# A change to a kernel

A Trainium2 kernel in raw Bass. Each change is traced through the code before it is run; then its result is given, and at the end why.

## The inputs

The reference program's inputs, by name, type and shape:

~~~text
x: float32 [2, 512, 128]
ctx_1024: float32 [2, 32, 128]
mask_BxSxS2_bf0: bool [2, 512, 32]
mask_BxS2_bf0: bool [2, 32]
mask_Bx1xSxS2_if1: int32 [2, 1, 512, 32]
L0_attn_qkv_w: float32 [384, 128]
L0_attn_qkv_b: float32 [384]
L0_attn_proj_w: float32 [128, 128]
L0_attn_proj_b: float32 [128]
L0_xattn_Wq: float32 [128, 128]
L0_xattn_bq: float32 [128]
L0_xattn_Wk: float32 [128, 128]
L0_xattn_bk: float32 [128]
L0_xattn_Wv: float32 [128, 128]
L0_xattn_bv: float32 [128]
L0_xattn_Wo: float32 [128, 128]
L0_xattn_bo: float32 [128]
L0_ffn_w1: float32 [512, 128]
L0_ffn_b1: float32 [512]
L0_ffn_w2: float32 [128, 512]
L0_ffn_b2: float32 [128]
L1_attn_Wq: float32 [128, 128]
L1_attn_Wk: float32 [128, 128]
L1_attn_Wv: float32 [128, 128]
L1_attn_Wo: float32 [128, 128]
L1_attn_bo: float32 [128]
L1_xattn_Wv: float32 [128, 128]
L1_xattn_Wk: float32 [128, 128]
L1_xattn_Wq: float32 [128, 128]
L1_xattn_Wo: float32 [128, 128]
L1_xattn_bo: float32 [128]
L1_ffn_W1: float32 [512, 128]
L1_ffn_b1: float32 [512]
L1_ffn_W2: float32 [128, 512]
L1_ffn_b2: float32 [128]
~~~

## The kernel

This version passes the check below. Parts that the changes do not touch are left out, as marked.

~~~python
from contextlib import ExitStack
import numpy as np
import concourse.bass as bass
from concourse import mybir
from concourse.alu_op_type import AluOpType as ALU
F32 = mybir.dt.float32
BF16 = mybir.dt.bfloat16
U8 = mybir.dt.uint8
I32 = mybir.dt.int32
ACT = mybir.ActivationFunctionType
AX = mybir.AxisListType
RMAX = bass.bass_isa.ReduceOp.max
RADD = bass.bass_isa.ReduceOp.add
B, S, D, H, S2, F = 2, 512, 128, 16, 32, 512
HD = D // H
P = 128
NT = B * S // P
TB = S // P
T = B * S
FC = F // P
SCALE = 1.0 / float(np.sqrt(HD))
ATTN = {0: 0, 1: 1, 3: 2, 4: 3}
TILED = {0: 0, 1: 1, 4: 2}
OUT_W = {0: "proj", 1: "xo0", 3: "ao", 4: "xo1"}
LAG = 4
ROUND = 1.5 * 2.0 ** 23
NEG = -1e30
W_AT = {}
_c = 0
for _n, _w in (("qkv", 384), ("proj", D), ("xq0", D), ("xk0", D), ("xv0", D), ("xo0", D), ("aq", D), ("ak", D),
               ("av", D), ("ao", D), ("xq1", D), ("xk1", D), ("xv1", D), ("xo1", D)):
    W_AT[_n] = (_c, _c + _w)
    _c += _w
W_COLS = _c
C_AT = {"bq": 0, "bk": 1, "xbq": 2, "xbk": 3, "b1": 4}
C_COLS = 4 + FC
R_AT = {}
_c = 0
for _n, _w in (("qkv_b", 384), ("xbv", D), ("res0", D), ("res1", D), ("res2", D), ("res3", D), ("res4", D), ("res5", D), ("g_b1", F)):
    R_AT[_n] = (_c, _c + _w)
    _c += _w
R_COLS = _c
K_AT = {}
_c = 0
for _n, _w in (("ident", P), ("headblk", P), ("head16", H), ("pairmask", 2), ("causal", P), ("causalT", P),
               ("blkK", H * S2), ("blkV", 4 * (D + H)), ("rep", H * S2)):
    K_AT[_n] = (_c, _c + _w)
    _c += _w
K_COLS = _c
K_FIRST = K_AT["causal"][0]
QKV_W = 3 * D
def constants():
    k = np.zeros((P, K_COLS), np.float32)
    p = np.arange(P)
    def put(name, a):
        k[:, K_AT[name][0]:K_AT[name][1]] = a.reshape(P, -1)
    put("ident", np.eye(P))
    put("headblk", (p[:, None] // HD == p[None, :] // HD))
    put("head16", (p[:, None] // HD == np.arange(H)[None, :]))
    put("pairmask", (p[:, None] // HD % 2 == np.arange(2)[None, :])
        & ((p[:, None] < 16 * PRODUCTS) | ((p[:, None] // 16 == PRODUCTS) & (p[:, None] % HD < 3))))
    put("causal", np.where(p[None, :] > p[:, None], NEG, 0.0))
    put("causalT", np.where(p[:, None] > p[None, :], NEG, 0.0))
    hk = np.arange(H * S2)
    put("blkK", (p[:, None] // HD == hk[None, :] // S2))
    v = np.zeros((P, 4, D + H))
    for j in range(4):
        v[:, j, :D] = (p[None, :] // HD == 4 * j + p[:, None] // S2)
        v[:, j, D:] = (np.arange(H)[None, :] == 4 * j + p[:, None] // S2)
    put("blkV", v)
    put("rep", np.where(p[:, None] < S2, p[:, None] == hk[None, :] % S2, 0.0))
    return k
PRODUCTS = 6
K_STACKS = ((0, 3), (3, 2), (5, 1))
K_READS = len(K_STACKS)
PAIRS = H // 2
ROWS1 = 16 * PRODUCTS
ROWS2 = ROWS1 + 16
COL1 = {3: 0, 2: 512, 0: 896, 1: 1024}
COL2 = {0: 0, 1: 512, 3: 896, 2: 1024}
HEADW = 1280
NH = B * H
QUAD = 4
EW = 32
LEAD = 5
def build(nc, x, xT, wT, cols, rows, consts, ctxT, w1, w2, g1, g2, m0, m1, out):
    ctx = ExitStack()
    with ctx:
        def sb(name, shape, dt=F32):
            return ctx.enter_context(nc.sbuf_tensor(name, shape, dt))
        names = {}
        def sem(name):
            if name not in names:
                names[name] = ctx.enter_context(nc.semaphore(name))
            return names[name]
        ps = ctx.enter_context(nc.psum_tensor("ps", [P, 8, 512], F32))
        bounceQ = nc.dram_tensor("bounceQ", (B, PRODUCTS * P, S), BF16, kind="Internal").ap()
        bounceK = nc.dram_tensor("bounceK", (B, 3 * P, S), BF16, kind="Internal").ap()
        def bank(n):
            return ps[:, n, :]
        W = sb("W", [P, W_COLS])
        C = sb("C", [P, C_COLS])
        R = sb("R", [P, R_COLS])
        K = sb("K", [P, K_COLS])
        XTQ = sb("XTQ", [P, 3 * T])
        XT = [XTQ[:, i * T:(i + 1) * T] for i in range(2)]
        QT = XTQ[:, 2 * T:3 * T]
        PE_ = XTQ[:, 0:2 * HEADW].rearrange("p (a n) -> p a n", a=2)
        X = [sb(f"X{i}", [P, NT, D]) for i in range(2)]
        XB = sb("XB", [P, NT, D])
        RES = sb("RES", [P, NT, D])
        rest = RES[:, :, :].rearrange("p (a t) d -> p a (t d)", a=2)
        stats = sb("stats", [P, NT, 6])
        mv = sb("mv", [P, NT, 2])
        rstd = sb("rstd", [P, NT])
        half = sb("half", [P, NT])
        varp = sb("varp", [P, NT])
        nmean = sb("nmean", [P, NT])
        nbias = sb("nbias", [P, NT])
        ATT = sb("ATT", [P, NT, D])
        ATTT = sb("ATTT", [P, T])
        identB = sb("identB", [P, P], BF16)
        causalB = sb("causalB", [P, P], BF16)
        causalTB = sb("causalTB", [P, P], BF16)
        repB = sb("repB", [S2, H * S2], BF16)
        eps1 = sb("eps1", [P, 1])
        HH = sb("HH", [P, FC * T])
        QKV = HH[:, 0:NT * 3 * D].rearrange("p (t c) -> p t c", t=NT)
        KS = HH[:, :].bitcast(BF16).rearrange("p (h n) -> p h n", h=PAIRS)
        scratch = sb("scratch", [P, 3 * T])
        KT, QE, KE = (scratch[:, i * T:(i + 1) * T] for i in range(3))
        SS = scratch[:, 0:T].rearrange("p (a h k) -> p a h k", a=2, h=H)
        PP = scratch[:, T:2 * T].rearrange("p (a n) -> p a n", a=2)
        PT = scratch[:, 2 * T:3 * T].rearrange("p (a n) -> p a n", a=2)
        parts = scratch[:, :].bitcast(BF16).rearrange("p (a c n) -> p a c n", a=2, c=3)
        QC, KC = parts[:, 0], parts[:, 1]
        KUall = [sb(f"KU{u}", [P, PAIRS * T], BF16) for u in range(2)]
        KU = [a[:, :].rearrange("p (h n) -> p h n", h=PAIRS) for a in KUall]
        HQ = KUall[0][:, 0:FC * T]
        XQ = KUall[0][:, 4 * T:5 * T]
        XQT = KUall[0][:, 5 * T:6 * T]
        xqf = KUall[0][:, 6 * T:8 * T].bitcast(F32)
        WNAMES = ("w1n", "w2n", "g1n", "g2n")
        WN = {n: KUall[1][:, 2 * F * i:2 * F * (i + 1)].bitcast(F32) for i, n in enumerate(WNAMES)}
        WQ = {n: KUall[1][:, F * (8 + i):F * (9 + i)] for i, n in enumerate(WNAMES)}
# ... lines 146 to 159 left out
        CT = sb("CT", [P, B * S2])
        CR = sb("CR", [P, B, 4, S2])
        xk = sb("xk", [P, 2, B * S2])
        KB = sb("KB", [P, 2, B, H, S2])
        VB = sb("VB", [P, 2, B, 4, D + H])
# ... lines 165 to 171 left out
        MB = sb("MB", [S2, 2, T], BF16)
# ... lines 173 to 175 left out
        VA = sb("VA", [P, NT, H, EW])
        QS = sb("QS", [P, PAIRS, T], BF16)
        negm = sb("negm", [P, NT, H])
        nrest = sb("nrest", [P, TB, QUAD])
        NS = sb("NS", [P, NT, H, HD], BF16)
        OT = sb("OT", [P, S])
        rz = sb("rz", [P, 2, TB, QUAD])
        WQT = {n: sb(n + "t", [P, F], BF16) for n in WN}
# ... lines 184 to 190 left out
        HQT = sb("HQT", [P, 2, F], BF16)
# ... lines 192 to 199 left out
        def w(name):
            return W[:, W_AT[name][0]:W_AT[name][1]]
        def row(name):
            return R[:, R_AT[name][0]:R_AT[name][1]]
        def k(name):
            return K[:, K_AT[name][0]:K_AT[name][1]]
        def tile(t, n=P):
            return slice(t * n, (t + 1) * n)
        def batch(b):
            return slice(b * TB, (b + 1) * TB)
        def heads(a):
            return a.unsqueeze(2).to_broadcast([P, a.shape[1], HD])
        def split(a, n):
            return a.rearrange("p (a b) -> p a b", b=n)
        block = ctx.enter_context(nc.Block())
        @block.sync
        def _(sp):
# ... lines 217 to 228 left out
            for n, a in (("w1n", w1), ("w2n", w2), ("g1n", g1), ("g2n", g2)):
                src = a.rearrange("(j p) d -> p j d", p=P) if a.shape[0] == F else a
                dst = split(WN[n][:, :], D) if a.shape[0] == F else WN[n][:, :]
                sp.dma_start(dst, src).then_inc(sem(n + "_loaded"), 16)
            sp.wait_ge(sem("ks_ones"), 1)
            for b in range(B):
                sl = slice(b * S, (b + 1) * S)
                first = 0
                for part, signal in enumerate(("q_high", "q_middle", "q_split")):
                    sp.wait_ge(sem(signal), b + 1)
                    times = 3 - part
# ... lines 240 to 258 left out
        def _(pool):
            chain = [0]
            def step(ins):
                chain[0] += 1
                ins.then_inc(sem("pool_step"), 1)
                pool.wait_ge(sem("pool_step"), chain[0])
# ... lines 265 to 270 left out
            pool.wait_ge(sem("consts0_loaded"), 16)
            nc.gpsimd.tensor_copy(identB[:, :], k("ident")).then_inc(sem("identB_ready"), 1)
            pool.wait_ge(sem("ctx_loaded"), 16)
            for b in range(B):
                last = nc.gpsimd.tensor_copy(CR[:, b, :, :], CT[:, tile(b, S2)].unsqueeze(1).to_broadcast([P, 4, S2]))
            last.then_inc(sem("ctxrep_ready"), 1)
            pool.wait_ge(sem("consts_loaded"), 16)
            nc.gpsimd.tensor_copy(causalB[:, :], k("causal"))
            nc.gpsimd.tensor_copy(causalTB[:, :], k("causalT")).then_inc(sem("causal_ready"), 1)
            nc.gpsimd.tensor_copy(repB[:, :], k("rep")[0:S2, :]).then_inc(sem("rep_ready"), 1)
# ... lines 281 to 313 left out
            def integers(n, g, scales, ternary):
                for j in range(scales):
                    sl = slice(j * F // scales, (j + 1) * F // scales)
                    last = nc.gpsimd.tensor_scalar(wtmp[:, sl], WN[g][:, sl], winv[:, n + j:n + j + 1], ROUND, ALU.mult, ALU.add)
                step(last)
                if ternary:
                    step(nc.gpsimd.tensor_scalar(wtmp[:, :], wtmp[:, :], ROUND + 1.0, ROUND - 1.0, ALU.min, ALU.max))
                nc.gpsimd.tensor_scalar(WQ[g][:, :], wtmp[:, :], ROUND, None, ALU.subtract).then_inc(sem(g + "_quantised"), 1)
                pool.wait_ge(sem(g + "_quantised"), 1)
# ... lines 323 to 326 left out
            for n, g, scales in ((0, "w1n", FC), (FC, "w2n", 1)):
                pool.wait_ge(sem(g + "_scaled"), 1)
                integers(n, g, scales, False)
            ln_pool(0)
            pool.wait_ge(sem("g1n_scaled"), 1)
            integers(5, "g1n", 1, True)
            pool.wait_ge(sem("g2n_scaled"), 1)
            integers(6, "g2n", 1, True)
            ln_pool(1)
            pool.wait_ge(sem("xmax_ready"), 1)
# ... lines 337 to 342 left out
        def _(act):
            def ln_apply(l):
                act.wait_ge(sem("ln_rstd"), B * l + 1)
                for t in range(TB):
                    last = nc.scalar.activation(X[(l + 1) % 2][:, t, :], RES[:, t, :], ACT.Identity,
                                                bias=nbias[:, t:t + 1], scale=rstd[:, t:t + 1])
                last.then_inc(sem("ln_applied0"), 1)
            def weights_copy(first):
                for n in (first, first + 1):
                    act.wait_ge(sem("wT_psum"), n + 1)
                    nc.scalar.copy(WQT[WNAMES[n]][:, :], bank(n).bitcast(BF16)[:, 0:F]).then_inc(sem("wT_ready"), 1)
            def xt_copy(l, b):
                act.wait_ge(sem("xT_psum"), B * (l - 1) + b + 1)
                nc.scalar.copy(XT[l % 2][:, b * S:(b + 1) * S], bank(4 + b)).then_inc(sem("xT_ready"), 1)
            def att_copy(l, b):
                act.wait_ge(sem("attT_psum"), B * ATTN[l] + b + 1)
                nc.scalar.copy(ATTT[:, b * S:(b + 1) * S], bank(4 + b)).then_inc(sem("attT_ready"), 1)
            def cross(l, n):
                for b in range(B):
                    xt_copy(l, b)
                    act.wait_ge(sem("xq_psum"), B * n + b + 1)
                    nc.scalar.activation(QT[:, b * S:(b + 1) * S], bank(4 + b), ACT.Identity,
                                         bias=C[:, 2:3] if n == 0 else 0.0).then_inc(sem("xq_ready"), 1)
                for t in range(NT):
                    act.wait_ge(sem("xs_shifted"), NT * n + t + 1)
# ... lines 368 to 392 left out
            for n in range(2):
                act.wait_ge(sem("xk_psum"), 2)
                nc.scalar.activation(xk[:, n, :], ps[:, 7, n * 64:n * 64 + 64], ACT.Identity,
                                     bias=C[:, 3:4] if n == 0 else 0.0).then_inc(sem("xk_ready"), 1)
            act.wait_ge(sem("eps_set"), 1)
            for b in range(B):
# ... lines 399 to 417 left out
            for b in range(B):
                sl = slice(b * S, (b + 1) * S)
                xt_copy(3, b)
                for n, (name, C3) in enumerate((("q", QC), ("k", KC))):
                    act.wait_ge(sem(f"a{name}_psum"), b + 1)
                    nc.scalar.copy(C3[:, 0, sl], bank(2 * n + b)).then_inc(sem(f"{name}_high"), 1)
                for n, (name, C3) in enumerate((("q", QC), ("k", KC))):
                    act.wait_ge(sem(f"{name}_rest"), b + 1)
                    nc.scalar.copy(C3[:, 1, sl], rest[:, n, :]).then_inc(sem(f"{name}_middle"), 1)
            for n in range(LEAD - 1, NH + LEAD + 1):
                c = n - LEAD
                g = (c + 1) // QUAD
                if (c + 1) % QUAD == 0 and g < NH // QUAD:
                    act.wait_ge(sem("negm_psum"), g + 1)
                    r = g * QUAD % H // 2
# ... lines 433 to 436 left out
                if 0 <= c < NH:
# ... lines 438 to 440 left out
                    nc.scalar.activation(PE_[:, c % 2, :], ps[:, 3:6, :].rearrange("p a b -> p (a b)")[:, 0:HEADW],
                                         ACT.Exp, scale=SCALE).then_inc(sem("aexp_ready"), 1)
                if c >= QUAD and c % QUAD == 0:
                    g = c // QUAD - 1
                    act.wait_ge(sem("pv_done"), c)
# ... lines 446 to 467 left out
        def _(dve):
            chain = [0]
            def step(ins):
                chain[0] += 1
                ins.then_inc(sem("dve_step"), 1)
                dve.wait_ge(sem("dve_step"), chain[0])
# ... lines 474 to 491 left out
            def attn_residual(l, order):
                def residual(b):
                    dve.wait_ge(sem("y_psum"), B * l + b + 1)
                    dve.wait_ge(sem("xb_ready"), B * order + b + 1)
                    step(nc.vector.tensor_tensor(RES[:, batch(b), :], split(bank(4 + b), D), XB[:, batch(b), :], ALU.add))
                return residual
            def cross(l, n):
                for t in range(NT + 3):
                    if t < NT:
                        dve.wait_ge(sem("xs_psum"), NT * n + t + 1)
                        s3 = split(bank(t % 2), S2)
                        step(nc.vector.tensor_reduce(xmax[:, t, :], s3, AX.X, ALU.max))
                        if t >= 2:
                            dve.wait_ge(sem("xp_ready"), NT * n + t - 1)
# ... lines 506 to 517 left out
            def int8_scales(n, by_chunk, at):
                dve.wait_ge(sem(n + "_loaded"), 16)
                c = FC if by_chunk else 1
                step(nc.vector.tensor_reduce(wam[:, at:at + c], split(WN[n][:, :], F // c), AX.X, ALU.max,
                                             apply_absolute_value=True))
                step(nc.vector.tensor_scalar(ws[:, at:at + c], wam[:, at:at + c], 1e-8, 1.0 / 127.0, ALU.max, ALU.mult))
                nc.vector.reciprocal(winv[:, at:at + c], ws[:, at:at + c]).then_inc(sem(n + "_scaled"), 1)
            def ternary_sums():
                for n, g in enumerate(("g1n", "g2n")):
                    dve.wait_ge(sem(g + "_loaded"), 16)
                    nc.vector.tensor_reduce(gsum[:, n:n + 1], WN[g][:, :], AX.X, ALU.add, apply_absolute_value=True
                                            ).then_inc(sem("gabs_ready"), 1)
            def ternary_scales():
                for n, g in enumerate(("g1n", "g2n")):
                    dve.wait_ge(sem("gall_ready"), n + 1)
                    step(nc.vector.tensor_scalar(ws[:, 5 + n:6 + n], gall[:, n:n + 1], 1.0 / (F * D), 1e-5, ALU.mult, ALU.max))
                    nc.vector.reciprocal(winv[:, 5 + n:6 + n], ws[:, 5 + n:6 + n]).then_inc(sem(g + "_scaled"), 1)
            def block_keys():
                dve.wait_ge(sem("consts_loaded"), 16)
                for n in range(2):
                    dve.wait_ge(sem("xk_ready"), n + 1)
                    for b in range(B):
                        last = nc.vector.tensor_tensor(KB[:, n, b, :, :], split(k("blkK"), S2),
                                                       xk[:, n, tile(b, S2)].unsqueeze(1).to_broadcast([P, H, S2]), ALU.mult)
                    last.then_inc(sem("kb_ready"), 1)
            def block_values(n):
                dve.wait_ge(sem("rows_loaded"), 16)
                for b in range(B):
                    dve.wait_ge(sem("xv_psum"), 2 * B)
                    src = ps[:, 6, tile(2 * n + b)]
                    if n == 0:
                        step(nc.vector.tensor_tensor(vrow[:, b, :], src, row("xbv"), ALU.add))
                    else:
                        step(nc.vector.tensor_copy(vrow[:, b, :], src))
                    blk = split(k("blkV"), D + H)
# ... lines 553 to 574 left out
            for b in range(B):
                dve.wait_ge(sem("sum_psum"), b + 1)
                for a in range(2):
                    step(nc.vector.tensor_tensor(wcon[:, b, a, :], ps[:, 2 + b, tile(a, H)], k("head16"), ALU.mult))
                    step(nc.vector.tensor_reduce(sums[:, b, a:a + 1], wcon[:, b, a, :], AX.X, ALU.add))
                    step(nc.vector.tensor_scalar(sums[:, b, a:a + 1], sums[:, b, a:a + 1], 1e-6, None, ALU.add))
                    last = nc.vector.tensor_scalar(wcon[:, b, a, :], k("head16"), sums[:, b, a:a + 1], None, ALU.mult)
# ... lines 582 to 587 left out
            for b in range(B):
                dve.wait_ge(sem("con_psum"), b + 1)
                step(nc.vector.tensor_scalar(alloc_in[:, b, :], ps[:, 2 + b, 0:TB * H], 1e-6, 1.0, ALU.add, ALU.min))
                nc.vector.tensor_scalar(alloc_in[:, b, :], alloc_in[:, b, :], -1.0, None, ALU.max).then_inc(sem("con_clipped"), 1)
            for b in range(B):
                dve.wait_ge(sem("comp_ready"), b + 1)
# ... lines 594 to 596 left out
                last.then_inc(sem("vcomp_ready"), 1)
            int8_scales("w1n", True, 0)
            int8_scales("w2n", False, FC)
            for b in range(B):
                dve.wait_ge(sem("kv_psum"), b + 1)
# ... lines 602 to 618 left out
            dve.wait_ge(sem("ln_applied1"), 2)
            step(nc.vector.tensor_reduce(fs[:, 0:1], X[0][:, :, :], AX.XY, ALU.max))
            nc.vector.tensor_copy(fs[:, 2:3], fs[:, 0:1]).then_inc(sem("xmax_ready"), 1)
            dve.wait_ge(sem("xall_ready"), 1)
            step(nc.vector.tensor_scalar(fs[:, 4:5], fall[:, 0:1], 1e-8, 1.0 / 255.0, ALU.max, ALU.mult))
            step(nc.vector.reciprocal(fs[:, 5:6], fs[:, 4:5]))
            dve.wait_ge(sem("xT_ready"), B * 1 + 2)
            step(nc.vector.tensor_scalar(xqf[:, :], XT[0][:, :], fs[:, 5:6], 0.0, ALU.mult, ALU.max))
            nc.vector.tensor_scalar(XQT[:, :], xqf[:, :], ROUND, ROUND, ALU.add, ALU.subtract).then_inc(sem("xint_ready"), 1)
            step(nc.vector.tensor_scalar(sc1[:, :], ws[:, 0:FC], fs[:, 4:5], None, ALU.mult))
# ... lines 629 to 632 left out
            for n in range(FC * B):
                j, b = n // B, n % B
                dve.wait_ge(sem("fh_ready"), n + 1)
                last = nc.vector.tensor_reduce(hmax[:, n:n + 1], HH[:, j * T + b * S:j * T + (b + 1) * S], AX.X, ALU.max)
            step(last)
            step(nc.vector.tensor_reduce(fs[:, 1:2], hmax[:, :], AX.X, ALU.max))
            nc.vector.tensor_copy(fs[:, 3:4], fs[:, 1:2]).then_inc(sem("hmax_ready"), 1)
            dve.wait_ge(sem("hall_ready"), 1)
            step(nc.vector.tensor_scalar(fs[:, 6:7], fall[:, 1:2], 1e-8, 1.0 / 255.0, ALU.max, ALU.mult))
            step(nc.vector.reciprocal(fs[:, 7:8], fs[:, 6:7]))
            for b in range(B):
                for j in range(FC):
                    sl = slice(j * T + b * S, j * T + (b + 1) * S)
                    last = nc.vector.tensor_scalar(HH[:, sl], HH[:, sl], fs[:, 7:8], ROUND, ALU.mult, ALU.add)
                step(last)
                for j in range(FC):
                    sl = slice(j * T + b * S, j * T + (b + 1) * S)
                    last = nc.vector.tensor_scalar(HQ[:, sl], HH[:, sl], ROUND, 255.0, ALU.subtract, ALU.min)
                last.then_inc(sem("hq_ready"), 1)
            dve.wait_ge(sem("srow_psum"), 1)
            step(nc.vector.tensor_scalar(srow[:, :], ps[:, 4, 0:D], fs[:, 6:7], None, ALU.mult))
            step(nc.vector.reciprocal(irow[:, :], srow[:, :]))
            step(nc.vector.tensor_tensor(brow[:, :], row("res2"), irow[:, :], ALU.mult))
            step(nc.vector.tensor_scalar(brow[:, :], brow[:, :], ROUND, ROUND, ALU.add, ALU.subtract))
            step(nc.vector.tensor_tensor(brow[:, :], brow[:, :], srow[:, :], ALU.mult))
            step(nc.vector.tensor_tensor(XB[:, :, :], X[0][:, :, :], brow[:, :].unsqueeze(1).to_broadcast([P, NT, D]), ALU.add))
            def ffn_residual(b):
                dve.wait_ge(sem("y_psum"), B * 2 + b + 1)
                step(nc.vector.tensor_tensor(RES[:, batch(b), :], split(bank(6 + b), D),
                                             srow[:, :].unsqueeze(1).to_broadcast([P, TB, D]), ALU.mult))
                step(nc.vector.tensor_tensor(RES[:, batch(b), :], RES[:, batch(b), :], XB[:, batch(b), :], ALU.add))
            layer_norm(2, ffn_residual)
            for b in range(B):
                sl = slice(b * S, (b + 1) * S)
                for n, (name, C3) in enumerate((("q", QC), ("k", KC))):
                    dve.wait_ge(sem(f"{name}_high"), b + 1)
                    if b:
                        dve.wait_ge(sem(f"{name}_split"), b)
                    else:
                        dve.wait_ge(sem("ln_applied1"), 3)
                    nc.vector.tensor_tensor(rest[:, n, :], bank(2 * n + b), C3[:, 0, sl], ALU.subtract
                                            ).then_inc(sem(f"{name}_rest"), 1)
                for n, (name, C3) in enumerate((("q", QC), ("k", KC))):
                    dve.wait_ge(sem(f"{name}_middle"), b + 1)
                    dve.wait_ge(sem(f"{name}_rest"), b + 1)
                    nc.vector.tensor_tensor(C3[:, 2, sl], rest[:, n, :], C3[:, 1, sl], ALU.subtract
                                            ).then_inc(sem(f"{name}_split"), 1)
            for b in range(B):
                dve.wait_ge(sem("av_psum"), b + 1)
                nc.vector.tensor_copy(VA[:, b * TB:(b + 1) * TB, :, 0:HD].rearrange("p t h d -> p (t h) d"),
                                      split(bank(6 + b), HD)).then_inc(sem("va_ready"), 1)
            def mask_keys(chunk):
                b, r = chunk // (PAIRS // 2), 2 * (chunk % (PAIRS // 2))
                sl = slice(b * S, (b + 1) * S)
                dve.wait_ge(sem(f"k_stacked{b}"), 16 * K_READS)
                if chunk == 0:
                    dve.wait_ge(sem("ks_ones"), 1)
                for u in range(2):
                    last = nc.vector.tensor_scalar(KU[u][:, r:r + 2, sl], KS[:, r:r + 2, sl], k("pairmask")[:, u:u + 1], None,
                                                   ALU.mult)
                last.then_inc(sem("ku_ready"), 1)
            def head_maxima(n):
                b, h = n // H, n % H
                dve.wait_ge(sem("s_psum"), n + 1)
                at = 3 * (n % 2) if n < LEAD else 0
                flat = ps[:, at:at + 3, :].rearrange("p a b -> p (a b)")
                for i in range(TB):
                    last = nc.vector.tensor_reduce(negm[:, b * TB + i, h:h + 1], flat[:, COL1[i]:COL1[i] + P * (i + 1)],
                                                   AX.X, ALU.max, negate=True)
                last.then_inc(sem("max_ready"), 1)
            def split_maxima(g):
                dve.wait_ge(sem("max_ready"), QUAD * (g + 1))
                b, h = g * QUAD // H, g * QUAD % H
                m = negm[:, b * TB:(b + 1) * TB, h:h + QUAD]
                high, middle, low = (NS[:, b * TB:(b + 1) * TB, h:h + QUAD, c] for c in range(3))
                step(nc.vector.tensor_copy(high, m))
                step(nc.vector.tensor_tensor(nrest[:, :, :], m, high, ALU.subtract))
                step(nc.vector.tensor_copy(middle, nrest[:, :, :]))
                nc.vector.tensor_tensor(low, nrest[:, :, :], middle, ALU.subtract).then_inc(sem("ns_ready"), 1)
            def normalise(g):
                dve.wait_ge(sem("oT_psum"), g + 1)
                b, h = g * QUAD // H, g * QUAD % H
                o = bank(6 + g % 2).rearrange("p (t j e) -> p t j e", t=TB, j=QUAD)
                step(nc.vector.reciprocal(rz[:, g % 2, :, :], o[:, :, :, HD]))
                for t in range(TB):
                    last = nc.vector.tensor_tensor(split(ATT[:, b * TB + t, h * HD:(h + QUAD) * HD], HD), o[:, t, :, 0:HD],
                                                   heads(rz[:, g % 2, t, :]), ALU.mult)
                last.then_inc(sem("quad_ready"), 1)
            dve.wait_ge(sem("ns_cleared"), 1)
            for chunk in range(2):
                mask_keys(chunk)
            for n in range(NH + LEAD + 3):
                if n < NH:
                    head_maxima(n)
                    if n % QUAD == QUAD - 1:
                        split_maxima(n // QUAD)
                    if n % 2 == 0 and 2 + n // 2 < PAIRS:
                        mask_keys(2 + n // 2)
                if n >= LEAD + 2 and (n - LEAD - 2) % QUAD == QUAD - 1:
                    normalise((n - LEAD - 2) // QUAD)
            layer_norm(3, attn_residual(3, 2))
            cross(4, 1)
            layer_norm(4, attn_residual(4, 3))
            dve.wait_ge(sem("ln_applied0"), 5)
            dve.wait_ge(sem("ln_applied1"), 5)
            step(nc.vector.tensor_reduce(tsc[:, 0, :], X[1][:, :, :], AX.X, ALU.max, apply_absolute_value=True))
            step(nc.vector.tensor_scalar(tsc[:, 0, :], tsc[:, 0, :], 1e-5, 1.0 / 127.0, ALU.max, ALU.mult))
            step(nc.vector.reciprocal(tsc[:, 1, :], tsc[:, 0, :]))
            step(nc.vector.tensor_scalar(tsc[:, 0, :], tsc[:, 0, :], ws[:, 5:6], None, ALU.mult))
            for t in range(NT):
                last = nc.vector.tensor_scalar(xqf[:, tile(t)], X[1][:, t, :], tsc[:, 1, t:t + 1], ROUND, ALU.mult, ALU.add)
            step(last)
            nc.vector.tensor_scalar(XQ[:, :], xqf[:, :], ROUND, 127.0, ALU.subtract, ALU.min).then_inc(sem("gx_ready"), 1)
            for pair in range(NT // 2 + 1):
                if pair < NT // 2:
                    for t in (2 * pair, 2 * pair + 1):
                        dve.wait_ge(sem("gh_psum"), t + 1)
                        nc.vector.scalar_tensor_tensor(HH[:, t * F:(t + 1) * F], bank(t % 4), tsc[:, 0, t:t + 1], row("g_b1"),
                                                       ALU.mult, ALU.add).then_inc(sem("gh_biased"), 1)
                if pair >= 1:
                    u = 2 * (pair - 1)
                    dve.wait_ge(sem("gh_ready"), u + 2)
                    hh = HH[:, u * F:(u + 2) * F]
                    step(nc.vector.tensor_reduce(tsc[:, 2, u:u + 2], split(hh, F), AX.X, ALU.max, apply_absolute_value=True))
                    step(nc.vector.tensor_scalar(tsc[:, 2, u:u + 2], tsc[:, 2, u:u + 2], 1e-5, 1.0 / 127.0, ALU.max, ALU.mult))
                    step(nc.vector.reciprocal(tsc[:, 3, u:u + 2], tsc[:, 2, u:u + 2]))
                    for v in (u, u + 1):
# ... lines 760 to 765 left out
            def ternary_residual(b):
                dve.wait_ge(sem("gy_psum"), TB * (b + 1))
                dve.wait_ge(sem("xb_ready"), B * 4 + b + 1)
                for t in range(b * TB, (b + 1) * TB):
                    last = nc.vector.scalar_tensor_tensor(RES[:, t, :], ps[:, 6 + b, tile(t % TB)], tsc[:, 2, t:t + 1],
                                                          XB[:, t, :], ALU.mult, ALU.add)
                step(last)
            layer_norm(5, ternary_residual)
        @block.tensor
        def _(pe):
            mm = nc.tensor.matmul
            def project(dst, name, src, b):
                return mm(dst, w(name), src[:, b * S:(b + 1) * S], start=True, stop=True)
            def transpose_att(l, b):
                if l == 3:
                    pe.wait_ge(sem("quad_ready"), H // QUAD * (b + 1))
                else:
                    pe.wait_ge(sem("att_ready"), NT * TILED[l] + TB * (b + 1))
                for i in range(TB):
                    last = nc.tensor.transpose(bank(4 + b)[:, tile(i)], ATT[:, b * TB + i, :], k("ident"))
                last.then_inc(sem("attT_psum"), 1)
            def project_out(l, b):
                pe.wait_ge(sem("attT_ready"), B * ATTN[l] + b + 1)
                for i in range(TB):
                    last = mm(bank(4 + b)[:, tile(i)], ATTT[:, tile(b * TB + i)], w(OUT_W[l]), start=True, stop=True)
                last.then_inc(sem("y_psum"), 1)
            def attention_tail(l):
                for b in range(B):
                    transpose_att(l, b)
                for b in range(B):
                    project_out(l, b)
            def transpose_x(l, b):
                pe.wait_ge(sem(f"ln_applied{b}"), l)
                for i in range(TB):
                    last = nc.tensor.transpose(bank(4 + b)[:, tile(i)], X[l % 2][:, b * TB + i, :], k("ident"))
                last.then_inc(sem("xT_psum"), 1)
            def queries(l, n, b):
                transpose_x(l, b)
                pe.wait_ge(sem("xT_ready"), B * (l - 1) + b + 1)
                project(bank(4 + b), f"xq{n}", XT[l % 2], b).then_inc(sem("xq_psum"), 1)
            def cross(l, n):
                queries(l, n, 0)
                pe.wait_ge(sem("xq_ready"), B * n + 1)
                for t in range(NT + 2):
                    if t < NT:
                        if t >= 2:
                            pe.wait_ge(sem("xs_shifted"), NT * n + t - 1)
                        mm(bank(t % 2), QT[:, tile(t)], KB[:, n, t // TB, :, :].rearrange("p h k -> p (h k)"),
                           start=True, stop=False)
                        mm(bank(t % 2), MB[:, n, tile(t)], repB[:, :], start=False, stop=True).then_inc(sem("xs_psum"), 1)
                    if t == 0:
                        queries(l, n, 1)
# ... lines 818 to 831 left out
                    if t >= 2:
# ... lines 833 to 836 left out
                        for j in range(4):
                            last = mm(bank(6 + u % 2)[:, 0:D + H], PT[:, u % 2, tile(j)], VB[:, n, u // TB, j, :],
                                      start=(j == 0), stop=(j == 3))
                        last.then_inc(sem("xo_psum"), 1)
# ... lines 841 to 844 left out
            for b in range(B):
                mm(bank(2 * b), w("qkv")[:, 0:D], XT[0][:, b * S:(b + 1) * S], start=True, stop=True)
                mm(bank(2 * b + 1), w("qkv")[:, D:2 * D], XT[0][:, b * S:(b + 1) * S], start=True, stop=True
                   ).then_inc(sem("fq_psum"), 1)
            for t in range(NT):
                if t >= 4:
                    pe.wait_ge(sem("qkv_biased"), t - 3)
                mm(ps[:, 4 + t % 4, 0:3 * D], XT[0][:, tile(t)], w("qkv"), start=True, stop=True).then_inc(sem("qkv_psum"), 1)
            pe.wait_ge(sem("fqk_ready"), 2)
            for b in range(B):
                pe.wait_ge(sem("wden_ready"), b + 1)
                for a, src in enumerate((QE, KE)):
                    for i in range(TB):
                        last = mm(ps[:, b, (a * TB + i) * H:(a * TB + i + 1) * H], src[:, tile(b * TB + i)], wden[:, b, a, :],
                                  start=True, stop=True)
                last.then_inc(sem("den_psum"), 1)
            pe.wait_ge(sem("qkv_biased"), NT)
            pe.wait_ge(sem("w_loaded"), 16)
            pe.wait_ge(sem("ctx_loaded"), 16)
            for n in range(2):
                mm(ps[:, 7, n * 64:n * 64 + 64], w(f"xk{n}"), CT[:, :], start=True, stop=True).then_inc(sem("xk_psum"), 1)
            pe.wait_ge(sem("ctxrep_ready"), 1)
            for n in range(2):
                for b in range(B):
                    mm(ps[:, 6, tile(2 * n + b)], CR[:, b, :, :].rearrange("p a k -> p (a k)"), w(f"xv{n}"),
                       start=True, stop=True).then_inc(sem("xv_psum"), 1)
            for b in range(B):
                pe.wait_ge(sem("den_ready"), b + 1)
                pe.wait_ge(sem("fqk_tok"), b + 1)
                for a, (lo, d) in enumerate(((D, 1), (0, 0))):
                    for i in range(TB):
                        last = mm(ps[:, 2 + b, tile(a, H)], QKV[:, b * TB + i, lo:lo + D], den[:, b, d, tile(i, H)],
                                  start=(i == 0), stop=(i == TB - 1))
                last.then_inc(sem("sum_psum"), 1)
            pe.wait_ge(sem("den_ready"), 2)
            for b in range(B):
                pe.wait_ge(sem("wcon_ready"), b + 1)
                for a, src in enumerate((QE, KE)):
                    for i in range(TB):
                        last = mm(ps[:, (b, 2 + b)[a], tile(i, H)], src[:, tile(b * TB + i)], wcon[:, b, a, :], start=True, stop=True)
                last.then_inc(sem("con_psum"), 1)
            pe.wait_ge(sem("qkv_biased"), NT)
            pe.wait_ge(sem("ones_set"), 1)
            for b in range(B):
                pe.wait_ge(sem("vcomp_ready"), b + 1)
                for i in range(TB):
                    mm(ps[:, 4 + b, 0:D], QKV[:, b * TB + i, D:2 * D], QKV[:, b * TB + i, 2 * D:3 * D],
                       start=(i == 0), stop=(i == TB - 1))
                for i in range(TB):
                    last = mm(ps[:, 4 + b, D:D + H], ones[:, :], comp[:, b, tile(i, H)], start=(i == 0), stop=(i == TB - 1))
                last.then_inc(sem("kv_psum"), 1)
            pe.wait_ge(sem("alloc_ready"), 2)
            for b in range(B):
                pe.wait_ge(sem("kvm_ready"), b + 1)
                for i in range(TB):
                    last = mm(bank(b)[:, tile(i)], QT[:, tile(b * TB + i)], kvm[:, b, :], start=True, stop=True)
                last.then_inc(sem("fo_psum"), 1)
            attention_tail(0)
            pe.wait_ge(sem("kb_ready"), 2)
            pe.wait_ge(sem("vb_ready"), 2 * B)
            pe.wait_ge(sem("masks_ready"), 1)
            cross(1, 0)
            pe.wait_ge(sem("identB_ready"), 1)
            for n, g in enumerate(("w1n", "w2n", "g1n", "g2n")):
                pe.wait_ge(sem(g + "_quantised"), 1)
                for j in range(FC):
                    last = nc.tensor.transpose(bank(n).bitcast(BF16)[:, tile(j)], WQ[g][:, tile(j)], identB[:, :])
                last.then_inc(sem("wT_psum"), 1)
            transpose_x(2, 0)
            transpose_x(2, 1)
            pe.wait_ge(sem("wT_ready"), 2)
            pe.wait_ge(sem("xint_ready"), 1)
            for n in range(FC * B):
                j, b = n // B, n % B
                if n == 2:
                    pe.wait_ge(sem("wT_ready"), 4)
                if n >= 4:
                    pe.wait_ge(sem("fh_ready"), n - 3)
                mm(bank(n % 4), WQT["w1n"][:, tile(j)], XQT[:, b * S:(b + 1) * S], start=True, stop=True).then_inc(sem("fh_psum"), 1)
            mm(ps[:, 4, 0:D], ws[:, FC:FC + 1].to_broadcast([P, P]), k("ident"), start=True, stop=True).then_inc(sem("srow_psum"), 1)
            for b in range(B):
                pe.wait_ge(sem("hq_ready"), b + 1)
                for i in range(TB):
                    t = b * TB + i
                    for j in range(FC):
                        last = mm(bank(6 + b)[:, tile(i)], HQ[:, j * T + t * P:j * T + (t + 1) * P], WQT["w2n"][:, tile(j)],
                                  start=(j == 0), stop=(j == FC - 1))
                last.then_inc(sem("y_psum"), 1)
            for b in range(B):
                transpose_x(3, b)
                pe.wait_ge(sem("xT_ready"), B * 2 + b + 1)
                project(bank(b), "aq", XT[1], b).then_inc(sem("aq_psum"), 1)
                project(bank(2 + b), "ak", XT[1], b).then_inc(sem("ak_psum"), 1)
                for i in range(TB):
                    last = mm(bank(6 + b)[:, tile(i)], XT[1][:, tile(b * TB + i)], w("av"), start=True, stop=True)
                last.then_inc(sem("av_psum"), 1)
            pe.wait_ge(sem("q_rest"), B)
            pe.wait_ge(sem("k_rest"), B)
            pe.wait_ge(sem("va_ready"), B)
            pe.wait_ge(sem("va_ones"), 1)
            pe.wait_ge(sem("causal_ready"), 1)
            def first_pass(n):
                b, h = n // H, n % H
                r, u = h // 2, h % 2
                t0 = b * TB
                if n >= 2:
                    pe.wait_ge(sem("max_ready"), n - 1 if n < LEAD else n)
                at = 3 * (n % 2) if n < LEAD else 0
                flat = ps[:, at:at + 3, :].rearrange("p a b -> p (a b)")
                for i in (3, 2, 0, 1):
                    o = flat[:, COL1[i]:COL1[i] + P * (i + 1)]
                    mm(o, QS[0:ROWS1, r, tile(t0 + i)], KU[u][0:ROWS1, r, t0 * P:(t0 + i + 1) * P], start=True, stop=True)
                    last = mm(o[:, i * P:(i + 1) * P], identB[:, :], causalB[:, :], start=False, stop=True,
                              skip_group_check=True)
                last.then_inc(sem("s_psum"), 1)
            def transpose_maxima(g):
                b, h = g * QUAD // H, g * QUAD % H
                pe.wait_ge(sem("ns_ready"), g + 1)
                if g >= 2:
                    pe.wait_ge(sem("quad_ready"), g - 1)
                for r in range(QUAD // 2):
                    for t in range(TB):
                        last = nc.tensor.transpose(split(bank(6 + g % 2).bitcast(BF16), S)[ROWS1:ROWS2, r, tile(t)],
                                                   NS[:, b * TB + t, h + 2 * r:h + 2 * r + 2, :].rearrange("p u c -> p (u c)"),
                                                   identB[:, :])
                last.then_inc(sem("negm_psum"), 1)
            def second_pass(c):
                b, h = c // H, c % H
                r, u = h // 2, h % 2
                t0 = b * TB
                if c % QUAD == 0:
                    pe.wait_ge(sem("negmT_ready"), c // QUAD + 1)
                if c == 0:
                    pe.wait_ge(sem("max_ready"), LEAD)
                else:
                    pe.wait_ge(sem("aexp_ready"), c)
                flat = ps[:, 3:6, :].rearrange("p a b -> p (a b)")
                for i in (0, 1, 3, 2):
                    o = flat[:, COL2[i]:COL2[i] + P * (TB - i)]
                    q = slice((t0 + i) * P, (t0 + TB) * P)
                    mm(o, KU[u][0:ROWS2, r, tile(t0 + i)], QS[0:ROWS2, r, q], start=True, stop=True)
                    last = mm(o[:, 0:P], identB[:, :], causalTB[:, :], start=False, stop=True, skip_group_check=True)
                last.then_inc(sem("sT_psum"), 1)
            def weigh(c):
                b, h = c // H, c % H
                j = h % QUAD
                pe.wait_ge(sem("aexp_ready"), c + 1)
                for i in range(TB):
                    last = mm(bank(6 + c // QUAD % 2)[EW * j:EW * (j + 1), i * P:S], VA[:, b * TB + i, h, :],
                              PE_[:, c % 2, COL2[i]:COL2[i] + P * (TB - i)], start=(i == 0), stop=(i == TB - 1))
                last.then_inc(sem("pv_done"), 1)
            def transpose_outputs(g):
                pe.wait_ge(sem("o_ready"), g + 1)
                for t in range(TB):
                    last = nc.tensor.transpose(bank(6 + g % 2)[:, tile(t)], OT[:, tile(t)], k("ident"))
                last.then_inc(sem("oT_psum"), 1)
            for n in range(NH + LEAD + 3):
                c = n - LEAD
                if n < NH and n % H == 0:
                    pe.wait_ge(sem(f"q_stacked{n // H}"), 16)
                if n < NH and n % 4 == 0:
                    pe.wait_ge(sem("ku_ready"), n // 4 + 1)
                if c >= -1 and (c + 1) % QUAD == 0 and c + 1 < NH:
                    transpose_maxima((c + 1) // QUAD)
                if n < NH:
                    first_pass(n)
                if 0 <= c < NH:
                    second_pass(c)
                if 0 <= c - 1 < NH:
                    weigh(c - 1)
                if c >= 2 and (c - 2) % QUAD == QUAD - 1:
                    transpose_outputs((c - 2) // QUAD)
            attention_tail(3)
            cross(4, 1)
            pe.wait_ge(sem("gx_ready"), 1)
            for t in range(NT):
                last = nc.tensor.transpose(bank(4).bitcast(BF16)[:, tile(t)], XQ[:, tile(t)], identB[:, :])
            last.then_inc(sem("gxT_psum"), 1)
            pe.wait_ge(sem("gxT_ready"), 1)
            for t in range(NT + LAG + 1):
                if t < NT:
                    if t >= 4:
                        pe.wait_ge(sem("gh_biased"), t - 3)
                    mm(bank(t % 4), XQT[:, tile(t)], WQT["g1n"][:, :], start=True, stop=True).then_inc(sem("gh_psum"), 1)
                if LAG <= t < NT + LAG:
                    u = t - LAG
                    pe.wait_ge(sem("ghq_ready"), u + 1)
                    if u >= 2:
                        pe.wait_ge(sem("ghT_ready"), u - 1)
                    for j in range(FC):
                        last = nc.tensor.transpose(bank(4 + u % 2).bitcast(BF16)[:, tile(j)], HQ[:, u * F + j * P:u * F + (j + 1) * P],
                                                   identB[:, :])
                    last.then_inc(sem("ghT_psum"), 1)
                if t >= LAG + 1:
                    u = t - LAG - 1
                    pe.wait_ge(sem("ghT_ready"), u + 1)
                    for j in range(FC):
                        last = mm(bank(6 + u // TB)[:, tile(u % TB)], HQT[:, u % 2, tile(j)], WQT["g2n"][:, tile(j)],
                                  start=(j == 0), stop=(j == FC - 1))
                    last.then_inc(sem("gy_psum"), 1)
def kernel(**inputs):
# ... lines 1046 to 1069 left out
    }
    nc = _bacc.Bacc("TRN2", target_bir_lowering=False, num_devices=1)
    fed, aps = {}, []
    for name, v in arrays.items():
        v = np.ascontiguousarray(v)
        fed["in_" + name] = v
        aps.append(nc.dram_tensor("in_" + name, v.shape, mybir.dt.from_np(v.dtype), kind="ExternalInput").ap())
    out = nc.dram_tensor("out_0", (B, S, D), F32, kind="ExternalOutput").ap()
# ... lines 1078 to 1081 left out
~~~

## The check

Each version is built for the chip and then run in the instruction-level simulator with its race detector on. The run must end, and the outputs must be finite and agree with the reference within bounds. A version can fail by a data race, a semaphore race, a deadlock, NaN or inf, wrong values, a read of memory that it has not written, or a refusal by the build. The simulator fills memory that was never written with NaN and refuses most reads of bytes that still belong to an earlier tile.

## Change 1, to the kernel above

~~~diff
--- before.py
+++ after.py
@@ -77,12 +77,14 @@
 ROWS1 = 16 * PRODUCTS
 ROWS2 = ROWS1 + 16
 COL1 = {3: 0, 2: 512, 0: 896, 1: 1024}
+FIRST_ORDER = (3, 2, 0, 1)
+BANK_READS = {0: 1, 1: 3, 3: 4}
 COL2 = {0: 0, 1: 512, 3: 896, 2: 1024}
 HEADW = 1280
 NH = B * H
 QUAD = 4
 EW = 32
-LEAD = 5
+LEAD = 6
 def build(nc, x, xT, wT, cols, rows, consts, ctxT, w1, w2, g1, g2, m0, m1, out):
     ctx = ExitStack()
     with ctx:
@@ -693,15 +695,15 @@
                 last.then_inc(sem("ku_ready"), 1)
             def head_maxima(n):
                 b, h = n // H, n % H
-                dve.wait_ge(sem("s_psum"), n + 1)
                 at = 3 * (n % 2) if n < LEAD else 0
                 flat = ps[:, at:at + 3, :].rearrange("p a b -> p (a b)")
-                for i in range(TB):
-                    last = nc.vector.tensor_reduce(negm[:, b * TB + i, h:h + 1], flat[:, COL1[i]:COL1[i] + P * (i + 1)],
-                                                   AX.X, ALU.max, negate=True)
-                last.then_inc(sem("max_ready"), 1)
+                for place, i in enumerate(FIRST_ORDER):
+                    if place in BANK_READS:
+                        dve.wait_ge(sem("s_psum"), TB * n + BANK_READS[place])
+                    nc.vector.tensor_reduce(negm[:, b * TB + i, h:h + 1], flat[:, COL1[i]:COL1[i] + P * (i + 1)],
+                                            AX.X, ALU.max, negate=True).then_inc(sem("max_ready"), 1)
             def split_maxima(g):
-                dve.wait_ge(sem("max_ready"), QUAD * (g + 1))
+                dve.wait_ge(sem("max_ready"), TB * QUAD * (g + 1))
                 b, h = g * QUAD // H, g * QUAD % H
                 m = negm[:, b * TB:(b + 1) * TB, h:h + QUAD]
                 high, middle, low = (NS[:, b * TB:(b + 1) * TB, h:h + QUAD, c] for c in range(3))
@@ -947,16 +949,16 @@
                 b, h = n // H, n % H
                 r, u = h // 2, h % 2
                 t0 = b * TB
-                if n >= 2:
-                    pe.wait_ge(sem("max_ready"), n - 1 if n < LEAD else n)
+                previous = n - 2 if n <= LEAD else n - 1
                 at = 3 * (n % 2) if n < LEAD else 0
                 flat = ps[:, at:at + 3, :].rearrange("p a b -> p (a b)")
-                for i in (3, 2, 0, 1):
+                for place, i in enumerate(FIRST_ORDER):
+                    if previous >= 0 and place in BANK_READS:
+                        pe.wait_ge(sem("max_ready"), TB * previous + BANK_READS[place])
                     o = flat[:, COL1[i]:COL1[i] + P * (i + 1)]
                     mm(o, QS[0:ROWS1, r, tile(t0 + i)], KU[u][0:ROWS1, r, t0 * P:(t0 + i + 1) * P], start=True, stop=True)
-                    last = mm(o[:, i * P:(i + 1) * P], identB[:, :], causalB[:, :], start=False, stop=True,
-                              skip_group_check=True)
-                last.then_inc(sem("s_psum"), 1)
+                    mm(o[:, i * P:(i + 1) * P], identB[:, :], causalB[:, :], start=False, stop=True,
+                       skip_group_check=True).then_inc(sem("s_psum"), 1)
             def transpose_maxima(g):
                 b, h = g * QUAD // H, g * QUAD % H
                 pe.wait_ge(sem("ns_ready"), g + 1)
@@ -975,7 +977,7 @@
                 if c % QUAD == 0:
                     pe.wait_ge(sem("negmT_ready"), c // QUAD + 1)
                 if c == 0:
-                    pe.wait_ge(sem("max_ready"), LEAD)
+                    pe.wait_ge(sem("max_ready"), TB * LEAD)
                 else:
                     pe.wait_ge(sem("aexp_ready"), c)
                 flat = ps[:, 3:6, :].rearrange("p a b -> p (a b)")
~~~

### Trace

1. The hunks, in order.
 - Constants: adds `FIRST_ORDER = (3, 2, 0, 1)` and `BANK_READS = {0: 1, 1: 3, 3: 4}`; `LEAD` goes from 5 to 6.
 - `head_maxima`: reads scores in `FIRST_ORDER`, waits `s_psum` at `TB * n + BANK_READS[place]`, and increments `max_ready` once per reduction. It touches PSUM banks 0-2 or 3-5, and `negm`.
 - `split_maxima`: the wait becomes `TB * QUAD * (g + 1)`.
 - `first_pass`: per-place waits on `max_ready` for head `previous`; `s_psum` increments once per tile.
 - `second_pass`: the wait at c == 0 becomes `TB * LEAD`.

2. Bank map. `COL1` in fp32 columns: i=3 covers 0..511 (first bank), i=2 covers 512..895 and i=0 covers 896..1023 (second bank), i=1 covers 1024..1279 (third bank). In `FIRST_ORDER` the counts that finish each bank are 1, 3 and 4. `BANK_READS` keys 0, 1 and 3 are the places where a new bank begins. Place 2 (i=0) shares the bank entered at place 1, whose wait already asked for 3. The table agrees with the map.

3. Can VectorE read a bank that TensorE is still writing? For n=0: place 0 waits `s_psum` >= 1, incremented by the causal matmul of i=3, the last write to the first bank. Place 1 waits >= 3, so both i=2 and i=0 have been written before either is read; a wait of 2 would have let i=0 collide, since the Trainium skill's PSUM page makes same-bank access by two engines an error even at disjoint columns. Place 3 waits >= 4. For n=31 the values are 125, 127 and 128, and TensorE gives 32 x 4 = 128. The increment sits on the second matmul of each tile; the skill's TensorE page says matmuls complete in program order, so the first is covered.

4. Can TensorE overwrite a bank still being read? `previous = n - 2 if n <= LEAD else n - 1`, with `at = 3 * (n % 2) if n < LEAD else 0`. By hand:
 - n=0, 1: previous is -2, -1; no wait; they enter banks 0-2 and 3-5 for the first time in this phase.
 - n=2: previous 0, banks 0-2, waits 1, 3, 4.
 - n=5: `at` = 3, previous 3, which used banks 3-5; waits 13, 15, 16.
 - n=6: `at` = 0, previous 4, the last user of banks 0-2, since head 5 sat in 3-5; waits 17, 19, 20.
 - n=7: previous 6, banks 0-2; waits 25, 27, 28.
 - n=31: previous 30; waits 121, 123, 124.
 
 The equality at n == LEAD is right for an even LEAD: head 5 is on the other side. The counts have one source, VectorE, whose queue the skill calls strict FIFO, and each increment is on the reduction itself.

5. Are banks 0-5 free for heads 0 and 1? Before the loop TensorE waits `q_rest` and `k_rest` at B, each raised by the subtraction that reads banks 0-3. That subtraction also follows `q_high` or `k_high`, ACT's copy of the same bank. Banks 4 and 5 were last read by `xt_copy(3, b)`, and TensorE waits `xT_ready` up to B*2+2 before projecting. Closed.

6. First use of banks 3-5 by `second_pass(0)`. It runs at n=6, after `first_pass(6)`, and waits `max_ready` >= 24: heads 0..5, four each. Head 5 is the last head in banks 3-5 and its four reductions are numbers 21..24. Later passes c >= 1 wait `aexp_ready` >= c, and heads from 6 on stay in 0-2. No overlap.

7. `split_maxima(g)`: g=0 waits 16 (heads 0..3), g=7 waits 128. All sixteen columns it reads in `negm` are then written, whatever order the tiles took.

8. Does LEAD = 6 make a cycle? TensorE runs `transpose_maxima(g)` at n = 4g + 5: n=5, 9, 13 and so on to 33. It needs `ns_ready` g+1, given by VectorE at n = 4g + 3, two trips earlier. VectorE at 4g+3 needs only `first_pass(4g+3)`, already issued. For g=2 (n=13) it also needs `quad_ready` 1, from `normalise(0)` at VectorE n=11 (11 - 8 = 3). That waits `oT_psum` 1, issued by TensorE at c=5, also n=11. It waits `o_ready` 1, whose producer is in omitted ACT lines; the printed ACT guard is c=4, waiting `pv_done` 4, and `weigh(3)` runs at TensorE c=4. VectorE now does split and normalise in one trip, split first; split(2) needs only heads 8..11. At TensorE n=12 the wait is for head 11, which precedes normalise in VectorE's trip. No cycle.

9. Do the per-bank waits create one? TensorE at n=7 waits for head 6; VectorE needs `s_psum` of head 6, issued the trip before. `mask_keys(2 + n // 2)` at n=6 waits only on `k_stacked1`, fed by DMAs from split parts that VectorE finished before this loop. `ku_ready` demands n // 4 + 1, at most 8, matching eight chunks.

10. Ends of the loops. TensorE and VectorE run n = 0..40. TensorE's c reaches 34; `transpose_outputs(7)` falls at c=33. VectorE's `normalise(7)` falls at n=39. ACT starts at n=5 with c=-1 and ends at c=32, the same c range as before, so groups 0..7 are all served.

11. Banks 6 and 7 with the longer lead. `transpose_maxima(0)` at n=5 writes bank 6, whose earlier reader was closed by `va_ready` B. `transpose_maxima(1)` at c=3 precedes `weigh(4)` at c=5. These positions depend on c alone, so LEAD does not move them against each other. `first_pass` reads `QS[0:ROWS1]`, rows 0..95, while the maxima belong at rows 96..111.

12. Other readers of the rescaled semaphores. Every printed wait on `max_ready` and `s_psum` was rescaled. Some ACT lines in this loop (433-436, 438-440, 446-467) are omitted and cannot be checked for such a wait; the printed ACT waits use `negm_psum` and `pv_done`.

13. Accumulation bits. The i=0 matmul with start=True clears bits across its bank, but i=2's causal add was already issued, and matmuls run in order. The write order within a bank is unchanged.

14. No fault was found. The riskiest new access is `first_pass(6)` writing banks 0-2 while head 5 may still be in reduction; `previous = n - 2 if n <= LEAD` with head 5 in banks 3-5 closes it. Next is i=0's bank sharing, closed by the 3 in `BANK_READS`. The forecast is a pass, with the omitted ACT lines as the remaining doubt.

Verdict before the run: it passes the check (chance of passing: 91 in 100).

### Result

The version passed the check.

## Why change 1 passed

A near version failed with a data race:

~~~text
PsumBankConflict: PSUM bank conflict (core 0): DVE READ(ps) and the earlier PE WRITE(ps) both use PSUM bank 1, partitions 0-31, and nothing orders them: the earlier instruction is PE instruction #303 and engine DVE is only synchronized with PE instructions through #301.
Prior Instruction I-2185 :  PE Matmult out=[dt.float32@ps_set+896:[[4096, 128], [1, 128]]] in=[dt.bfloat16@causalB_set:[[128, 128], [1, 128]], dt.bfloat16@identB_set:[[128, 128], [1, 128]]] start_tensor_calc=False stop_tensor_calc=True tile_size=(128, 128) tile_position=(0, 0)  update:S[s_psum]++1
[cut]
~~~

From that version to this one:

~~~diff
--- before.py
+++ after.py
@@ -699,5 +699,6 @@
                 flat = ps[:, at:at + 3, :].rearrange("p a b -> p (a b)")
                 for place, i in enumerate(FIRST_ORDER):
-                    dve.wait_ge(sem("s_psum"), TB * n + place + 1)
+                    if place in BANK_READS:
+                        dve.wait_ge(sem("s_psum"), TB * n + BANK_READS[place])
                     nc.vector.tensor_reduce(negm[:, b * TB + i, h:h + 1], flat[:, COL1[i]:COL1[i] + P * (i + 1)],
                                             AX.X, ALU.max, negate=True).then_inc(sem("max_ready"), 1)
~~~

The change splits one signal per head into four, so VectorE may start reducing a head while TensorE still writes the rest of it. The danger is a bank that holds two tiles. By `COL1`, i=2 takes columns 512..895 and i=0 takes 896..1023, both in one 512-column bank, and `FIRST_ORDER = (3, 2, 0, 1)` writes i=2 first.

`BANK_READS = {0: 1, 1: 3, 3: 4}` with `if place in BANK_READS:` holds the reduction of i=2 until `TB * n + 3`, so both tiles of that bank are finished.

The near version waits `TB * n + place + 1`, which at place 1 is only `TB * n + 2`: i=2 is done, i=0 is not. Its message names that pair: a DVE read against the PE write at `ps_set+896`, the start of i=0, in bank 1. It comes from `causalB` and updates `s_psum`. DVE is synchronized through PE #301 and the write is #303, which fits i=0's two matmuls being the ones not waited for.

The rule is in the Trainium skill's PSUM page and in the message: two engines must not touch one bank and quadrant unordered, even at disjoint columns. In the other direction, `TB * previous + BANK_READS[place]` in `first_pass` holds TensorE off a bank until its old tiles are reduced.

The trace in hindsight. The forecast was right. Step 3 decided it: it says that at place 1 "a wait of 2 would have let i=0 collide", which is the near version's failure. Step 2's bank map gives the counts 1, 3 and 4 behind it, and step 4 closes the overwriting direction with counts that recompute. Steps 8, 10 and 12 touch ACT lines that are left out; the simulator pass settles those doubts for this build and run, the absence of a deadlock included, and settles nothing about the chip.

To carry over. When one semaphore increment per head is split into one per tile, map each tile to its PSUM bank and check that the first read of a bank waits for the last tile written there, not only for its own.
